# Relu linear attention, layer normalisation and a top-2 mixture of experts

A Trainium2 kernel in raw Bass, and a series of changes to it. Each change is traced through the code, then its result is given.

The kernel runs 8 batches of 512 tokens through an attention phase, routes every token to two of eight experts, and finishes with an expert phase and a last normalisation. `batches` calls the `attention(b, prev, cur)` of the tensor, scalar and vector engines so that body `b` builds keys, queries, `gram` and `mix` for batch `b` while it finishes outputs and routing for batch `b - 1`; body 0 has only the current part and body 8 only the previous part. For the attention phase, fp32 operands are split into a high part, written by the scalar engine, and a low remainder, written by the vector or GpSimd engine, and `three` multiplies them on the tensor engine into PSUM tensors such as `psA`, `psG` and `psO`. The engines are ordered by semaphores, whose waits in the attention phase are mostly counts per batch, such as 4 `k_l`, 2 `g_l`, 2 `m_l` and 24 `route`, and `Steps` counts the vector engine's own dependent chains.

## The inputs

The reference program's inputs, by name, type and shape:

~~~text
L0_attn_x: float32 [8, 512, 128]
L0_attn_W_qkv: float32 [128, 3072]
L0_attn_W_f: float32 [64, 64]
L0_attn_b_f: float32 [64]
L0_attn_W_out: float32 [1024, 128]
L0_attn_b_out: float32 [128]
L0_ffn_gate_w: float32 [8, 128]
L0_ffn_w1: float32 [512, 8, 128]
L0_ffn_b1: float32 [8, 512]
L0_ffn_w2: float32 [128, 8, 512]
L0_ffn_b2: float32 [8, 128]
~~~

## The kernel

This version passes the check below. Parts that the changes do not touch are left out, as marked.

~~~python
from contextlib import ExitStack
import numpy as np
import concourse.bass as bass
from concourse import mybir
ALU = mybir.AluOpType
ACT = mybir.ActivationFunctionType
AX_X = mybir.AxisListType.X
F32 = mybir.dt.float32
F32R = mybir.dt.float32r
BF16 = mybir.dt.bfloat16
I32 = mybir.dt.int32
U32 = mybir.dt.uint32
ds = bass.ds
P = 128
D = 128
B, S = 8, 512
N = B * S
TILES = S // P
H, DH = 16, 64
HD = H * DH
CH = HD // P
E, F = 8, 512
FC = F // P
TOPK = 2
BLK = 256
NBLK = (N * TOPK + E * (BLK - 1)) // BLK
REGION = N + BLK
ROW = D + 4
FILL = 4
XS_ROWS = E * REGION + 1024
NOWHERE = E * REGION
LN_EPS = 1e-5
NORM_EPS = 1e-6
RSQRT_SEED = float(0x5F3759DF)
SLOTS = 6
PARTS_AT = (0, 4, 6)
W1_ROW = F + FC
_C = {}
# ... lines 39 to 43 left out
C_COLS = _at
def shape_constants():
    c = np.zeros((P, C_COLS), np.float32)
    def put(name, value):
        lo, hi = _C[name]
        value = np.asarray(value, np.float32).reshape(-1, hi - lo)
        c[:len(value) if len(value) > 1 else P, lo:hi] = value
# ... lines 51 to 64 left out
def program(nc, x, xT, wqkvT, wf, bf, wout, bout, gwT, w1, w2, b2, consts, out):
    ctx = ExitStack()
    with ctx:
        def sb(name, shape, dt=F32):
            return ctx.enter_context(nc.sbuf_tensor(name, shape, dt))
        def pb(name, shape, dt=F32):
            return ctx.enter_context(nc.psum_tensor(name, shape, dt))
        def sem(name):
            return ctx.enter_context(nc.semaphore(name))
        xs = nc.dram_tensor("expert_rows", [XS_ROWS, ROW], F32, kind="Internal").ap()
        ys = nc.dram_tensor("expert_results", [TOPK * N, D], F32, kind="Internal").ap()
        b2p = nc.dram_tensor("b2_parts", [3, S + E * D], BF16, kind="Internal").ap()
        cst = sb("cst", [P, C_COLS])
        def con(name, rows=P):
            lo, hi = _C[name]
            return cst[0:rows, lo:hi]
# ... lines 81 to 181 left out
        N_STEPS, LN_STEPS, ST_STEPS, ROUTE_STEPS = 7, 15, 2 * TILES, 24
        TOP_AT, HOT_AT = 10, 13
        class Steps:
            def __init__(self, eng, which, done):
                self.eng, self.which, self.n = eng, which, done
            def __call__(self, ins):
                ins.then_inc(self.which, 1)
                self.n = self.n + 1
            def wait(self):
                self.eng.wait_ge(self.which, self.n)
        def wait_alone(eng, which, value):
            eng.wait_ge(which, value)
            eng.nop(nofuse=True)
        def batches(eng, body):
            body(0, False, True)
            body(1, True, True)
            with eng.Fori(2, B) as b:
                body(b, True, True)
            body(B, True, False)
        def blocks(eng, body):
            for u in range(SLOTS):
                body(u, u, 0)
            with eng.Fori(1, NBLK // SLOTS) as i:
                for u in range(SLOTS):
                    body(SLOTS * i + u, u, i)
            for u in range(NBLK % SLOTS):
                body(NBLK // SLOTS * SLOTS + u, u, NBLK // SLOTS)
        def earlier(n, u, i, back):
            return n - back, (u - back) % SLOTS, i - (u < back)
        last_blocks = [(n, n % SLOTS, n // SLOTS) for n in (NBLK - 2, NBLK - 1)]
        def later(n, least):
            return not isinstance(n, int) or n >= least
        def groups(body):
            for h in range(2):
                for j in range(4):
                    body(h, j, 4 * h + j)
        block = ctx.enter_context(nc.Block())
        @block.sync
        def _(sp):
            sp.wait_ge(cleared, 2)
            sp.dma_start(wqkvT_sb, wqkvT.rearrange("(c p) d -> p c d", p=P)).then_inc(in_fold, 16)
            for r in (0, DH):
                sp.dma_start(wfd[r:r + DH, r:r + DH], wf).then_inc(in_fold, 16)
            wout_v = wout.rearrange("(c a p) n -> a p c n", a=2, p=DH)
            for a in range(2):
                sp.dma_start(woutd[DH * a:DH * a + DH, :, a, :], wout_v[a]).then_inc(in_fold, 16)
            x_v = x.rearrange("(t p) d -> p t d", p=P)
            sp.dma_start(xT_raw[:, 0:S], xT[:, 0:S]).then_inc(in_x0, 16)
            sp.dma_start(x_raw[:, 0:TILES, :], x_v[:, 0:TILES, :]).then_inc(in_x0, 16)
            sp.dma_start(xT_raw[:, S:N], xT[:, S:]).then_inc(in_x, 16)
            sp.dma_start(x_raw[:, TILES:, :], x_v[:, TILES:, :]).then_inc(in_x, 16)
            sp.wait_ge(zero_ready, 2)
            sp.dma_start(xs.rearrange("(p r f) c -> p r (f c)", p=P, f=FILL),
                         zeros[:, :, :].rearrange("p f c -> p (f c)")[:, None, :]
                         .broadcast_to([P, XS_ROWS // P // FILL, FILL * ROW])).then_inc(filled, 16)
            sp.wait_ge(b2_stored, 48)
            sp.wait_ge(table, 2)
            def load_weights(n, u):
                expert = sp.value_load(tabi[0:1, 0, ds(n, 1)], min_val=0, max_val=E - 1)
                sp.dma_start(w1_raw[u], w1[ds(expert, 1), :, :].rearrange("a p n -> (a p) n")).then_inc(e_w[u], 16)
                sp.dma_start(w2_raw[u][:, :, :], w2[ds(expert, 1), :, :].rearrange("a p (c n) -> (a p) c n", c=FC)).then_inc(e_v[u], 16)
                sp.dma_start(b2_row[u][:, :], b2p[:, ds(expert * D + S, D)]).then_inc(e_v[u], 16)
            def load_rows(n, u):
                first = sp.value_load(tabi[0:1, 1, ds(n, 1)], min_val=0, max_val=NOWHERE)
                sp.dma_start(xrow[u], xs[ds(first, BLK), :].rearrange("(c p) d -> p c d", p=P)).then_inc(e_x[u], 16)
            for u in range(SLOTS):
                load_weights(u, u)
            sp.wait_ge(scattered, 16 * TILES * TOPK * B)
            for u in range(SLOTS):
                load_rows(u, u)
            def load(n, u, i):
                if isinstance(n, int) and n < SLOTS:
                    return
                wait_alone(sp, e_down, n - SLOTS + 1)
                load_weights(n, u)
                wait_alone(sp, e_y, n - SLOTS + 1)
                wait_alone(sp, e_out[u], 32 * i)
                load_rows(n, u)
            blocks(sp, load)
            for u in range(SLOTS):
                sp.wait_ge(e_out[u], 32 * ((NBLK - u + SLOTS - 1) // SLOTS))
            ya_v = ys[0:N, :].rearrange("(t p) d -> p t d", p=P)
            yb_v = ys[N:2 * N, :].rearrange("(t p) d -> p t d", p=P)
            def fetch(h, j, g):
                at = slice(g * TILES, (g + 1) * TILES)
                if h:
                    sp.wait_ge(f_sum[j], h)
                sp.dma_start(ya[:, at, :], ya_v[:, at, :]).then_inc(f_in[j], 16)
                sp.dma_start(yb[:, at, :], yb_v[:, at, :]).then_inc(f_in[j], 16)
            groups(fetch)
        @block.gpsimd
        def _(pool):
# ... lines 274 to 276 left out
            def low(out_, full_, hi_):
                return pool.tensor_tensor(out_, full_, hi_.bitcast(F32), ALU.subtract)
            def scatter(b, prev, cur):
                if cur:
                    pool.wait_ge(x_h, b + 1)
                    low(x_lo[:, :, :], x_raw[:, ds(b * TILES, TILES), :], x_hi[:, :, :]).then_inc(x_l, 1)
                    pool.wait_ge(xT_h, b + 2)
                    low(xT_lo[:, :], xT_raw[:, ds((b + 1) * S, S)], xT_hi[:, :]).then_inc(xT_l, 1)
                if not prev:
                    return
                if isinstance(b, int) and b == 1:
                    pool.wait_ge(filled, 16)
                wait_alone(pool, route, ROUTE_STEPS * b)
# ... lines 290 to 296 left out
            def store(n, u, i):
                wait_alone(pool, e_y, n + 1)
                for c in range(2):
                    pool.indirect_dma_start(ys, bass.IndirectOffsetOnAxis(ap=xrow[u][:, c, D:D + 1].bitcast(I32), axis=0),
                                            yrow[u][:, c, :], None, bounds_check=TOPK * N - 1, oob_is_err=False).then_inc(e_out[u], 16)
            blocks(pool, store)
            def add(h, j, g):
                at = slice(g * TILES, (g + 1) * TILES)
                pool.wait_ge(f_in[j], 32 * (h + 1))
                pool.tensor_tensor(ya[:, at, :], ya[:, at, :], yb[:, at, :], ALU.add).then_inc(f_sum[j], 1)
            groups(add)
        @block.tensor
        def _(pe):
            mm = pe.matmul
            def three(outp, a_hi, a_lo, b_hi, b_lo, start=True, stop=True):
                mm(outp, a_hi, b_hi, start=start, stop=False)
                mm(outp, a_hi, b_lo, start=False, stop=False)
                return mm(outp, a_lo, b_hi, start=False, stop=stop)
# ... lines 315 to 328 left out
            pe.wait_ge(cast, 9)
            pe.wait_ge(bf_in, 48)
            pe.wait_ge(gwc_ready, 1)
            pe.wait_ge(fold_lo, 4)
            def attention(b, prev, cur):
                def spread(c):
                    if c == 0:
                        pe.wait_ge(n_step, N_STEPS * b)
                        pe.wait_ge(g_l, 2 * b)
                    if c >= 2:
                        pe.wait_ge(qn_done, CH * (b - 1) + c - 1)
                    mm(psG[:, c % 2, :], sel_b[:, c, :], rT[:, :], start=True, stop=True).then_inc(bc_pe, 1)
                def output(c):
                    if c == 0:
                        pe.wait_ge(m_l, 2 * b)
                        pe.wait_ge(route, ROUTE_STEPS * (b - 1))
                    pe.wait_ge(qn_l, CH * (b - 1) + c + 1)
                    three(psO[:, :], m_hi[:, c, :], m_lo[:, c, :], qn_hi[:, c % 2, :], qn_lo[:, c % 2, :],
                          start=c == 0, stop=c == CH - 1).then_inc(o_pe, 1)
                def keys(t):
                    if t == 0:
                        pe.wait_ge(xT_l, b + 1)
                    if t < 2 and prev:
                        pe.wait_ge(m_l, 2 * b - 1 + t)
                    if t >= 2:
                        pe.wait_ge(k_l, TILES * b + t - 1)
                    at = slice(t * P, (t + 1) * P)
                    for h in range(2):
                        to = psA[:, t % 2, h * 512:(h + 1) * 512]
                        cols = slice(h * 512, (h + 1) * 512)
                        mm(to, ones_b[0:3, :], bf_rows[:, :], start=True, stop=False)
                        mm(to, xT_hi[:, at], wk_hi[:, cols], start=False, stop=False)
                        mm(to, xT_hi[:, at], wk_lo[:, cols], start=False, stop=False)
                        last = mm(to, xT_lo[:, at], wk_hi[:, cols], start=False, stop=True)
                    last.then_inc(k_pe, 1)
                def queries(i):
                    if i < 2:
                        pe.wait_ge(k_l, TILES * b + i + 3)
                    elif i == 2:
                        pe.wait_ge(q_done, CH // 2 * b + 2)
                    else:
                        pe.wait_ge(krow_done, b + 1)
                    for j in range(2):
                        c = 2 * i + j
                        at = slice(c * P, (c + 1) * P)
                        last = three(psA[:, (i + i // 2) % 2, j * 512:(j + 1) * 512], wq_hi[:, at], wq_lo[:, at], xT_hi[:, :], xT_lo[:, :])
                    last.then_inc(q_pe, 1)
                def logits():
                    pe.wait_ge(zT_done, b)
                    for j in range(TILES):
                        last = mm(psS_l[:, j, :], zT[:, j * P:(j + 1) * P], gwc[:, :], start=True, stop=True)
                    last.then_inc(l_pe, 1)
                    for j in range(TILES):
                        last = pe.transpose(psO_z[:, j, :], zT[:, j * P:(j + 1) * P], con("ident"))
                    last.then_inc(z_pe, 1)
                def ranks():
                    pe.wait_ge(x1_done, TILES * b)
                    pe.wait_ge(route, ROUTE_STEPS * (b - 1) + HOT_AT)
                    mm(psO_c[:, :, :], tri_b[:, :], hot_sum[:, :, :], start=True, stop=False)
                    for j in range(TILES):
                        last = mm(psO_c[:, j + 1:, :], ones_b[:, :], hot_sum[:, j:j + 1, :].broadcast_to([P, TILES - j, E]),
                                  start=False, stop=j == TILES - 1)
                    last.then_inc(c_pe, 1)
                def sums():
                    pe.wait_ge(q_done, CH // 2 * b + 1)
                    pe.wait_ge(k_l, TILES * (b + 1))
                    for h in range(2):
                        cols = slice(h * 512, (h + 1) * 512)
                        for t in range(TILES):
                            mm(psA_k[:, cols], ones_r[:, :], k_hi[:, t, cols], start=t == 0, stop=False)
                            last = mm(psA_k[:, cols], ones_r[:, :], k_lo[:, t, cols], start=False, stop=t == TILES - 1)
                    last.then_inc(ks_pe, 1)
                def turn_sums():
                    pe.wait_ge(krow_done, b + 1)
                    if prev:
                        pe.wait_ge(qn_done, CH * b)
                    for c in range(CH):
                        last = mm(psG_k[:, c, :], krow[0:1, c * P:(c + 1) * P], con("ones", 1)[:, 0:2], start=True, stop=True)
                    last.then_inc(ksT_pe, 1)
                def gram(h):
                    if h == 0:
                        pe.wait_ge(x_l, b + 1)
                    else:
                        pe.wait_ge(ks_done, b + 1)
                    cols = slice(h * 512, (h + 1) * 512)
                    for t in range(TILES):
                        last = three(psG[:, h, :], x_hi[:, t, :], x_lo[:, t, :], k_hi[:, t, cols], k_lo[:, t, cols],
                                     start=t == 0, stop=t == TILES - 1)
                    last.then_inc(g_pe, 1)
                def norms():
                    pe.wait_ge(ks_done, b + 1)
                    pe.wait_ge(q_done, CH // 2 * (b + 1))
                    if prev:
                        pe.wait_ge(route, ROUTE_STEPS * (b - 1) + 1)
                    for c in range(CH):
                        last = mm(psS[:, :], ksd[:, c, :, :].rearrange("p r h -> p (r h)"), q_act[:, c, :], start=c == 0, stop=c == CH - 1)
                    last.then_inc(n_pe, 1)
                def mix(half):
                    pe.wait_ge(g_l, 2 * b + half + 1)
                    for i in range(CH // 2):
                        c = half * CH // 2 + i
                        at, cols = slice(c * P, (c + 1) * P), slice(2 * c * D, 2 * (c + 1) * D)
                        last = three(psA[:, half, i * 256:(i + 1) * 256], g_hi[:, at], g_lo[:, at], vo_hi[:, cols], vo_lo[:, cols])
                    last.then_inc(m_pe, 1)
                if cur:
                    keys(0)
                    keys(1)
                if prev:
                    spread(0)
                    spread(1)
                for t in range(TILES):
                    if prev:
                        if 2 * t + 2 < CH:
                            spread(2 * t + 2)
                        output(2 * t)
                        if 2 * t + 3 < CH:
                            spread(2 * t + 3)
                        output(2 * t + 1)
                    if cur:
                        (keys if t < 2 else queries)((t + 2) % TILES)
                if cur:
                    sums()
                if prev:
                    logits()
                if cur:
                    queries(2)
                    turn_sums()
                    queries(3)
                    gram(0)
                    norms()
                if prev:
                    ranks()
                if cur:
                    gram(1)
                    mix(0)
                    mix(1)
            batches(pe, attention)
            def turn_rows(n, u, i):
                pe.wait_ge(e_x[u], 16 * i + 16)
                if later(n, 2):
                    pe.wait_ge(e_Tl, n - 1)
                for c in range(2):
                    last = pe.transpose(psX[u % 2][:, c * P:(c + 1) * P], xrow[u][:, c, 0:D], con("ident"))
                last.then_inc(e_T, 1)
            def first_layer(n, u, i):
                v = u % 2
                pe.wait_ge(e_Tl, n + 1)
                pe.wait_ge(e_wl, n + 1)
                if later(n, 2):
                    pe.wait_ge(e_gelu, FC * (n - 1))
                at = slice(v * BLK, (v + 1) * BLK)
                for c in range(FC):
                    w = slice(v * F + c * P, v * F + (c + 1) * P)
                    last = three(psH[v][:, c, :], wq_hi[:, w], wq_lo[:, w], xT_hi[:, at], xT_lo[:, at])
                    last.then_inc(e_up, 1)
            def second_layer(n, u, i):
                v = u % 2
                pe.wait_ge(e_v[u], 32 * i + 32)
                pe.wait_ge(e_gelu, FC * (n + 1))
                if later(n, 2):
                    pe.wait_ge(e_y, n - 1)
                for t in range(2):
                    mm(psY[v][:, t, :], ones_b[0:3, :], b2_row[u][:, :], start=True, stop=False)
                    for c in range(FC):
                        last = mm(psY[v][:, t, :], hT[v][:, c, t * P:(t + 1) * P], w2_raw[u][:, c, :], start=False, stop=c == FC - 1)
                last.then_inc(e_down, 1)
            def experts(n, u, i):
                turn_rows(n, u, i)
                if later(n, 1):
                    first_layer(*earlier(n, u, i, 1))
                if later(n, 2):
                    second_layer(*earlier(n, u, i, 2))
# ... lines 501 to 505 left out
        def _(act):
            def hi(out_, in_, func=ACT.Copy, **kw):
                return act.activation(out_, in_, func, **kw)
            act.dma_start(cst[:, :], consts).then_inc(in_c, 16)
            act.dma_start(bias_raw[:, 0:S].rearrange("p (h d) -> p h d", d=DH), bf[None, None, :].broadcast_to([1, S // DH, DH])).then_inc(in_bias, 16)
            act.dma_start(bias_raw[:, S:], b2).then_inc(in_bias, 16)
            act.dma_start(gw[:, :], gwT).then_inc(in_small, 16)
# ... lines 513 to 516 left out
            for i in range(3):
                act.dma_start(bf_rows[i:i + 1, :], bias_row[i][:, 0:S]).then_inc(bf_in, 16)
                act.dma_start(b2p[i:i + 1, :], bias_row[i]).then_inc(b2_stored, 16)
            folded = [(wq_hi[:, :], 0), (wk_hi[:, :], 1), (vo_hi[:, 0:1024], 0), (vo_hi[:, 1024:], 1)]
# ... lines 521 to 525 left out
            def attention(b, prev, cur):
                def out_hi(c):
                    act.wait_ge(qn_done, CH * (b - 1) + c + 1)
                    act.wait_ge(o_pe, CH * (b - 1) + max(c - 1, 0))
                    hi(qn_hi[:, c % 2, :], qn[:, c % 2, :]).then_inc(qn_h, 1)
                def key_hi(t):
                    act.wait_ge(k_pe, TILES * b + t + 1)
                    if t == 0:
                        act.wait_ge(g_pe, 2 * b)
                        act.wait_ge(ks_pe, b)
                    hi(k_hi[:, t, :], psA[:, t % 2, :], ACT.Relu).then_inc(k_h, 1)
                def query(i):
                    act.wait_ge(q_pe, CH // 2 * b + i + 1)
                    if prev:
                        act.wait_ge(n_pe, b)
                        act.wait_ge(qn_done, CH * (b - 1) + 2 * i + 2)
                    hi(q_act[:, 2 * i:2 * i + 2, :], psA[:, (i + i // 2) % 2, :].rearrange("p (c s) -> p c s", c=2), ACT.Relu,
                       bias=bf_col[:, 0:1]).then_inc(q_done, 1)
                if cur:
                    key_hi(0)
                    key_hi(1)
                for t in range(TILES):
                    if prev:
                        out_hi(2 * t)
                    if cur:
                        if t == 0 and not (isinstance(b, int) and b == 0):
                            act.wait_ge(in_x, 32)
                        if t in (1, 2):
                            key_hi(t + 1)
                        if t == 3:
                            query(0)
                    if prev:
                        out_hi(2 * t + 1)
                if cur:
                    query(1)
                    act.wait_ge(g_pe, 2 * b)
                    hi(x_hi[:, :, :], x_raw[:, ds(b * TILES, TILES), :]).then_inc(x_h, 1)
                    act.wait_ge(ks_pe, b + 1)
                    if prev:
                        act.wait_ge(ksT_pe, b)
                    hi(krow[:, :], psA_k[0:1, :]).then_inc(krow_done, 1)
                    query(2)
                    query(3)
                if prev:
                    act.wait_ge(ln_step, LN_STEPS * b)
                    for j in range(TILES):
                        act.activation(x1[:, ds((b - 1) * TILES + j, 1), :], psO_z[:, j:j + 1, :], ACT.Identity,
                                       bias=ln[:, 3, j:j + 1], scale=ln[:, 1, j:j + 1]).then_inc(x1_done, 1)
                    act.wait_ge(route, ROUTE_STEPS * (b - 1) + TOP_AT)
                    act.activation(tope[:, :, :], topd[:, :, :], ACT.Exp).then_inc(exp_done, 1)
                if cur:
                    if isinstance(b, int) and b == 0:
                        act.wait_ge(in_x, 32)
                    act.wait_ge(q_pe, CH // 2 * (b + 1))
                    hi(xT_hi[:, :], xT_raw[:, ds((b + 1) * S, S)]).then_inc(xT_h, 1)
# ... lines 581 to 585 left out
                    for h in range(2):
# ... lines 587 to 590 left out
                        for a in range(2):
                            r = slice(DH * a, DH * (a + 1))
                            hi(m_hi[r, h * CH // 2:(h + 1) * CH // 2, :], m_v[r, :, a, :]).then_inc(m_h, 1)
            batches(act, attention)
            act.wait_ge(xT_l, B + 1)
            def gelu(n, u, i):
                v = u % 2
                act.wait_ge(e_w[u], 16 * i + 16)
                for c in range(FC):
                    act.wait_ge(e_up, FC * n + c // 2 * 2 + 2)
                    if c == 0 and later(n, 2):
                        act.wait_ge(e_down, n - 1)
                    act.activation(hT[v][:, c, :], psH[v][:, c, :], ACT.Gelu_apprx_tanh,
                                   bias=w1_raw[u][:, F + c:F + c + 1]).then_inc(e_gelu, 1)
            def experts(n, u, i):
                act.wait_ge(e_T, n + 1)
                if later(n, 2):
                    act.wait_ge(e_up, FC * (n - 1))
                v = u % 2
                hi(xT_hi[:, v * BLK:(v + 1) * BLK], psX[v]).then_inc(e_Th, 1)
                if later(n, 1):
                    gelu(*earlier(n, u, i, 1))
# ... lines 613 to 615 left out
            def finish(h, j, g):
                act.wait_ge(f_ln, LN_STEPS * (h + 1))
                for t in range(TILES):
                    at = slice(g * TILES + t, g * TILES + t + 1)
                    col = slice(j * TILES + t, j * TILES + t + 1)
                    act.activation(yb[:, at, :], x1[:, at, :], ACT.Identity,
                                   bias=ln[:, 3, col], scale=ln[:, 1, col]).then_inc(f_norm, 1)
                act.wait_ge(f_norm, TILES * (g + 1))
                at = slice(g * TILES, (g + 1) * TILES)
                act.dma_start(out_v[:, at, :], yb[:, at, :]).then_inc(f_out[j], 16)
# ... lines 626 to 629 left out
        def _(dve):
            def lo(out_, full_, hi_):
                return dve.tensor_tensor(out_, full_, hi_.bitcast(F32), ALU.subtract)
            def norm_steps(step, cols):
                v, y, t, nb = (ln[:, i, cols] for i in range(4))
                step(dve.tensor_scalar(v, mv[:, cols, 1], LN_EPS, None, ALU.add))
                step.wait()
                step(dve.tensor_scalar(y.bitcast(I32), v.bitcast(I32), -0.5, RSQRT_SEED, ALU.mult, ALU.add))
                for _ in range(3):
                    step.wait()
                    step(dve.tensor_tensor(t, v, y, ALU.mult))
                    step.wait()
                    step(dve.tensor_tensor(t, t, y, ALU.mult))
                    step.wait()
                    step(dve.tensor_scalar(t, t, -0.5, 1.5, ALU.mult, ALU.add))
                    step.wait()
                    step(dve.tensor_tensor(y, y, t, ALU.mult))
                step.wait()
                step(dve.scalar_tensor_tensor(nb, mv[:, cols, 0], -1.0, y, ALU.mult, ALU.mult))
            dve.memset(zeros[:, :, :], 0.0).then_inc(zero_ready, 1)
            dve.wait_ge(zero_ready, 1)
# ... lines 651 to 661 left out
            dve.wait_ge(in_bias, 32)
            step = Steps(dve, bias_step, 0)
            for i in range(3):
                step(dve.tensor_copy(bias_row[i], bias_raw[:, :]))
# ... lines 666 to 674 left out
            dve.wait_ge(b2_stored, 48)
            dve.wait_ge(bf_in, 48)
            dve.wait_ge(mean_pe, 1)
            dve.wait_ge(in_small, 64)
            dve.scalar_tensor_tensor(gwc[:, :], psS[:, 0:E], -1.0 / D, gw[:, :], ALU.mult, ALU.add).then_inc(gwc_ready, 1)
            def attention(b, prev, cur):
                def normalise(c):
                    dve.wait_ge(bc_pe, CH * (b - 1) + c + 1)
                    dve.wait_ge(qn_l, CH * (b - 1) + max(c - 1, 0))
                    dve.tensor_tensor(qn[:, c % 2, :], q_act[:, c, :], psG[:, c % 2, :], ALU.mult).then_inc(qn_done, 1)
                def out_lo(c):
                    dve.wait_ge(qn_h, CH * (b - 1) + c + 1)
                    lo(qn_lo[:, c % 2, :], qn[:, c % 2, :], qn_hi[:, c % 2, :]).then_inc(qn_l, 1)
                def key_lo(t):
                    dve.wait_ge(k_h, TILES * b + t + 1)
                    dve.scalar_tensor_tensor(k_lo[:, t, :], psA[:, t % 2, :], 0.0, k_hi[:, t, :].bitcast(F32),
                                             ALU.max, ALU.subtract).then_inc(k_l, 1)
                step = Steps(dve, route, ROUTE_STEPS * (b - 1))
                def choose():
                    dve.wait_ge(l_pe, b)
                    step(dve.tensor_tensor(logit[:, :, :], psS_l, ln[:, 1, 0:TILES][:, :, None].broadcast_to([P, TILES, E]), ALU.mult))
                    wait_alone(dve, step.which, step.n)
                    for j in range(TILES):
                        step(dve.max(top[:, j, :], logit[:, j, :]))
                    wait_alone(dve, step.which, step.n)
                    for j in range(TILES):
                        step(dve.max_index(topi[:, j, :], top[:, j, :], logit[:, j, :]))
                    step(dve.tensor_tensor(topd[:, :, :], top[:, :, :], top[:, :, 0:1].broadcast_to([P, TILES, 8]), ALU.subtract))
                    step.wait()
                    step(dve.tensor_copy(topf[:, :, :], topi[:, :, 0:TOPK]))
                    step.wait()
                    step(dve.tensor_tensor(hot[:, :, :, :].rearrange("p t k e -> p (t k) e"),
                                           con("iota")[:, None, :].broadcast_to([P, TILES * TOPK, E]),
                                           topf[:, :, :].rearrange("p t k -> p (t k)")[:, :, None].broadcast_to([P, TILES * TOPK, E]),
                                           ALU.is_equal))
                    step.wait()
                    step(dve.tensor_tensor(hot_sum[:, 0:TILES, :], hot[:, :, 0, :], hot[:, :, 1, :], ALU.add))
                    dve.wait_ge(exp_done, b)
                    step(dve.tensor_reduce(den[:, 0, :], tope[:, :, :], AX_X, ALU.add))
                    step.wait()
                    step(dve.reciprocal(den[:, 1, :], den[:, 0, :]))
                    step.wait()
                    dve.wait_ge(scattered, 16 * TILES * TOPK * (b - 1))
                    step(dve.tensor_tensor(rows[:, :, :, D + 1], tope[:, :, 0:TOPK],
                                           den[:, 1, :][:, :, None].broadcast_to([P, TILES, TOPK]), ALU.mult))
                    step(dve.tensor_copy(rows[:, :, :, D].bitcast(I32), dest[:, :, :]))
                    step.wait()
                    step(dve.tensor_scalar(dest[:, :, :], dest[:, :, :], float(S), None, ALU.add))
                    dve.wait_ge(x1_done, TILES * b)
                    step(dve.tensor_copy(rows[:, :, :, 0:D],
                                         x1[:, ds((b - 1) * TILES, TILES), :][:, :, None, :].broadcast_to([P, TILES, TOPK, D])))
                def place():
                    dve.wait_ge(c_pe, b)
                    step(dve.tensor_tensor(rank[:, :, :], psO_c[:, 0:TILES, :], base[:, None, :].broadcast_to([P, TILES, E]), ALU.add))
                    step.wait()
                    step(dve.tensor_tensor(base[:, :], base[:, :], psO_c[:, TILES, :], ALU.add))
                    step(dve.tensor_tensor(picked[:, :, :, :], hot[:, :, :, :],
                                           rank[:, :, None, :].broadcast_to([P, TILES, TOPK, E]), ALU.mult))
                    step.wait()
                    step(dve.tensor_reduce(posf[:, :, :], picked[:, :, :, :], AX_X, ALU.add))
                    step.wait()
                    step(dve.tensor_copy(pos[:, :, :], posf[:, :, :]))
                if cur:
                    key_lo(0)
                if prev:
                    normalise(0)
                    normalise(1)
                for t in range(TILES):
                    if prev:
                        out_lo(2 * t)
                        if 2 * t + 2 < CH:
                            normalise(2 * t + 2)
                    if cur and t + 1 < TILES:
                        key_lo(t + 1)
                    if prev:
                        out_lo(2 * t + 1)
                        if 2 * t + 3 < CH:
                            normalise(2 * t + 3)
                if prev:
                    dve.wait_ge(o_pe, CH * b)
                    dve.scalar_tensor_tensor(zT[:, :], psO[:, :], bout_col[:, 0:1], xT_raw[:, ds((b - 1) * S, S)],
                                             ALU.add, ALU.add).then_inc(zT_done, 1)
                    dve.wait_ge(z_pe, b)
                    st = Steps(dve, st_step, ST_STEPS * (b - 1))
                    for j in range(TILES):
                        st(dve.bn_stats(stats[:, j, :], psO_z[:, j, :]))
                    wait_alone(dve, st.which, st.n)
                    for j in range(TILES):
                        st(dve.bn_aggr(mv[:, j, :], stats[:, j, :]))
                    st.wait()
                if cur:
                    dve.wait_ge(ksT_pe, b + 1)
                    dve.wait_ge(n_pe, b)
                    dve.tensor_tensor(ksd[:, :, :, :], con("mask").rearrange("p (c h) -> p c h", h=H)[:, :, None, :].broadcast_to([P, CH, P // H, H]),
                                      psG_k[:, :, 0:1][:, :, :, None].broadcast_to([P, CH, P // H, H]), ALU.mult).then_inc(ks_done, 1)
                if prev:
                    norm_steps(Steps(dve, ln_step, LN_STEPS * (b - 1)), slice(0, TILES))
                    dve.wait_ge(ln_step, LN_STEPS * b)
                    choose()
                def gram_lo(h):
                    cols = slice(h * 512, (h + 1) * 512)
                    dve.wait_ge(g_h, 2 * b + h + 1)
                    lo(g_lo[:, cols], psG[:, h, :], g_hi[:, cols]).then_inc(g_l, 1)
                def mixed_lo(h):
                    m_v = psA[:, h, :].rearrange("p (c a d) -> p c a d", c=CH // 2, a=2)
                    dve.wait_ge(m_h, 4 * b + 2 * h + 2)
                    for a in range(2):
                        r, cs = slice(DH * a, DH * (a + 1)), slice(h * CH // 2, (h + 1) * CH // 2)
                        lo(m_lo[r, cs, :], m_v[r, :, a, :], m_hi[r, cs, :]).then_inc((m_l0, m_l)[a], 1)
                if cur:
                    gram_lo(0)
                    dve.wait_ge(n_pe, b + 1)
                    ns = Steps(dve, n_step, N_STEPS * b)
                    ns(dve.tensor_scalar(rn[:, 0, :], psS[:, :], NORM_EPS, None, ALU.add))
                if prev:
                    place()
                if cur:
                    ns.wait()
                    for h in range(2):
                        half = slice(h * S // 2, (h + 1) * S // 2)
                        ns(dve.reciprocal(rn[:, 1, half], rn[:, 0, half]))
                        if h == 0:
                            gram_lo(1)
                    mixed_lo(0)
                    mixed_lo(1)
                    ns.wait()
                    r1, r2 = slice(PARTS_AT[1] * H, P), slice(PARTS_AT[2] * H, P)
                    ns(dve.tensor_copy(rT[:, :], rn[:, 1, :]))
                    ns.wait()
                    ns(dve.tensor_tensor(rn[r1, 0, :], rn[r1, 1, :], rT[r1, :], ALU.subtract))
                    ns.wait()
                    ns(dve.tensor_copy(rT[r1, :], rn[r1, 0, :]))
                    ns.wait()
                    ns(dve.tensor_tensor(rT[r2, :], rn[r2, 0, :], rT[r2, :], ALU.subtract))
            batches(dve, attention)
            first_ = con("first", 1)
            dve.wait_ge(route, ROUTE_STEPS * B)
            tb = Steps(dve, tab_step, 0)
            tb(dve.tensor_tensor(cnt[:, 0, :], base[0:1, :], first_, ALU.subtract))
            tb.wait()
            tb(dve.tensor_tensor(full[:, :, :], cnt[:, 0, :][:, :, None].broadcast_to([1, E, 16]),
                                 con("step", 1).rearrange("p (e s) -> p e s", e=E), ALU.is_gt))
            tb.wait()
            tb(dve.tensor_reduce(cnt[:, 1, :], full[:, :, :], AX_X, ALU.add))
            tb.wait()
            tb(dve.tensor_tensor(upto_n[:, :, :], con("upto", 1).rearrange("p (a e) -> p a e", a=E),
                                 cnt[:, 1:2, :].broadcast_to([1, E, E]), ALU.mult))
            tb.wait()
            tb(dve.tensor_reduce(cnt[:, 2, :], upto_n[:, :, :], AX_X, ALU.add))
            tb.wait()
            tb(dve.tensor_tensor(past[:, 0, :, :], cnt[:, 2:3, :].broadcast_to([1, NBLK, E]),
                                 con("block", 1)[:, :, None].broadcast_to([1, NBLK, E]), ALU.is_le))
            tb.wait()
            tb(dve.tensor_reduce(tab[:, 0, :], past[:, 0, :, :], AX_X, ALU.add))
            tb(dve.tensor_tensor(past[:, 1, :, :], past[:, 0, :, :], cnt[:, 1:2, :].broadcast_to([1, NBLK, E]), ALU.mult))
            tb.wait()
            tb(dve.tensor_reduce(tab[:, 1, :], past[:, 1, :, :], AX_X, ALU.add))
            tb.wait()
            tb(dve.tensor_tensor(tab[:, 2, :], con("block", 1), tab[:, 1, :], ALU.subtract))
            tb.wait()
            tb(dve.tensor_scalar(tab[:, 3, :], tab[:, 2, :], float(BLK), None, ALU.mult))
            tb.wait()
            tb(dve.scalar_tensor_tensor(tab[:, 4, :], tab[:, 0, :], float(REGION), tab[:, 3, :], ALU.mult, ALU.add))
            tb.wait()
            dve.tensor_scalar(tabi[:, 0, :], tab[:, 0, :], float(E - 1), None, ALU.min).then_inc(table, 1)
            dve.tensor_scalar(tabi[:, 1, :], tab[:, 4, :], float(NOWHERE), None, ALU.min).then_inc(table, 1)
            def result(n, u, i):
                v = u % 2
                dve.wait_ge(e_down, n + 1)
                if later(n, SLOTS):
                    dve.wait_ge(e_out[u], 32 * i)
                dve.tensor_scalar(yrow[u][:, 0, :], psY[v][:, 0, :], xrow[u][:, 0, D + 1:D + 2], None, ALU.mult).then_inc(e_y0, 1)
                dve.tensor_scalar(yrow[u][:, 1, :], psY[v][:, 1, :], xrow[u][:, 1, D + 1:D + 2], None, ALU.mult).then_inc(e_y, 1)
            def experts(n, u, i):
                v = u % 2
                at, ws = slice(v * BLK, (v + 1) * BLK), slice(v * F, (v + 1) * F)
                dve.wait_ge(e_w[u], 16 * i + 16)
                if later(n, 2):
# ... lines 853 to 863 left out
            def add_and_measure(h, j, g):
# ... lines 865 to 872 left out
                if h and j == 0:
                    wait_alone(dve, f_ln, LN_STEPS)
                for t in range(TILES):
                    st(dve.bn_aggr(mv[:, j * TILES + t, :], stats[:, j * TILES + t, :]))
# ... lines 877 to 882 left out
def kernel(L0_attn_x, L0_attn_W_qkv, L0_attn_W_f, L0_attn_b_f, L0_attn_W_out, L0_attn_b_out,
# ... lines 884 to 886 left out
    def f(a):
        return np.ascontiguousarray(a)
# ... lines 889 to 899 left out
    args = {n: nc.dram_tensor(n, a.shape, mybir.dt.from_np(a.dtype), kind="ExternalInput").ap() for n, a in arrays.items()}
    out = nc.dram_tensor("out", (B, S, D), F32, kind="ExternalOutput").ap()
# ... lines 902 to 905 left out
~~~

## The check

Each version is built for the chip and then run in the instruction-level simulator with its race detector on. The run must end, and the outputs must be finite and agree with the reference within bounds. A version can fail by a data race (a PSUM bank conflict among them), a semaphore race, a deadlock, NaN or inf, wrong values, a read of memory that it has not written, or a refusal by the build. The simulator fills memory that was never written with NaN and refuses most reads of bytes that still belong to an earlier tile.

## Change 1, to the kernel above

~~~diff
--- before.py
+++ after.py
@@ -734,22 +734,21 @@
                     step(dve.tensor_reduce(posf[:, :, :], picked[:, :, :, :], AX_X, ALU.add))
                     step.wait()
                     step(dve.tensor_copy(pos[:, :, :], posf[:, :, :]))
-                if cur:
-                    key_lo(0)
                 if prev:
                     normalise(0)
                     normalise(1)
+                if cur and not prev:
+                    key_lo(0)
                 for t in range(TILES):
                     if prev:
-                        out_lo(2 * t)
-                        if 2 * t + 2 < CH:
-                            normalise(2 * t + 2)
+                        for c in (2 * t, 2 * t + 1):
+                            out_lo(c)
+                            if c + 2 < CH:
+                                normalise(c + 2)
+                            if cur and c == 0:
+                                key_lo(0)
                     if cur and t + 1 < TILES:
                         key_lo(t + 1)
-                    if prev:
-                        out_lo(2 * t + 1)
-                        if 2 * t + 3 < CH:
-                            normalise(2 * t + 3)
                 if prev:
                     dve.wait_ge(o_pe, CH * b)
                     dve.scalar_tensor_tensor(zT[:, :], psO[:, :], bout_col[:, 0:1], xT_raw[:, ds((b - 1) * S, S)],
~~~

The change makes the vector engine run `key_lo(0)` after `normalise(2)` when a previous batch exists, and each later `key_lo(t + 1)` after both `out_lo` calls of its turn. Two things are to be checked: whether `out_lo(2 * t + 1)` can get its `qn_h` count without a `k_l` increment now queued behind it, and whether `key_lo(0)` still runs exactly once per current batch, the first included.

On the scalar engine, which raises `qn_h`, `out_hi(1)` stands behind `key_hi(0)` and `key_hi(1)`, `out_hi(3)` behind `key_hi(2)`, `out_hi(5)` behind `key_hi(3)` and `out_hi(7)` behind `query(0)`. The first two need `keys(0)` and `keys(1)`, which wait on no `k_l`. The others need `keys(2)`, `keys(3)` and `queries(0)`, which wait for 1, 2 and 3 `k_l` of the batch. The vector engine has issued 2 `key_lo` calls before `out_lo(3)`, 3 before `out_lo(5)` and 4 before `out_lo(7)`. The `output` calls ahead of those matmuls need `qn_l` 2, 4 and 6, from `out_lo` calls already passed. Every count comes from in front of its waiter.

In body 0 `prev` is False, and `if cur and not prev:` issues `key_lo(0)`. In bodies 1 to 7 the test `if cur and c == 0:` holds once, in turn 0. Body 8 has `cur` False and issues none. With `key_lo(1)` to `key_lo(3)` from the turns, `k_l` rises by 4 per batch, which is what `sums` counts with `TILES * (b + 1)`.

Verdict: it passes the check.

Result: the version passed the check.

## Change 2, on top of change 1

~~~diff
--- before.py
+++ after.py
@@ -231,6 +231,7 @@
             sp.dma_start(xT_raw[:, S:N], xT[:, S:]).then_inc(in_x, 16)
             sp.dma_start(x_raw[:, TILES:, :], x_v[:, TILES:, :]).then_inc(in_x, 16)
             sp.wait_ge(zero_ready, 2)
+            sp.wait_ge(bf_in, 48)
             sp.dma_start(xs.rearrange("(p r f) c -> p r (f c)", p=P, f=FILL),
                          zeros[:, :, :].rearrange("p f c -> p (f c)")[:, None, :]
                          .broadcast_to([P, XS_ROWS // P // FILL, FILL * ROW])).then_inc(filled, 16)
@@ -430,15 +431,18 @@
                         at, cols = slice(c * P, (c + 1) * P), slice(2 * c * D, 2 * (c + 1) * D)
                         last = three(psA[:, half, i * 256:(i + 1) * 256], g_hi[:, at], g_lo[:, at], vo_hi[:, cols], vo_lo[:, cols])
                     last.then_inc(m_pe, 1)
-                if cur:
-                    keys(0)
-                    keys(1)
                 if prev:
                     spread(0)
                     spread(1)
+                if cur:
+                    keys(0)
+                if prev:
+                    spread(2)
+                if cur:
+                    keys(1)
                 for t in range(TILES):
                     if prev:
-                        if 2 * t + 2 < CH:
+                        if 2 < 2 * t + 2 < CH:
                             spread(2 * t + 2)
                         output(2 * t)
                         if 2 * t + 3 < CH:
@@ -446,19 +450,18 @@
                         output(2 * t + 1)
                     if cur:
                         (keys if t < 2 else queries)((t + 2) % TILES)
-                if cur:
-                    sums()
                 if prev:
                     logits()
                 if cur:
+                    sums()
                     queries(2)
                     turn_sums()
                     queries(3)
-                    gram(0)
                     norms()
                 if prev:
                     ranks()
                 if cur:
+                    gram(0)
                     gram(1)
                     mix(0)
                     mix(1)
@@ -543,19 +546,15 @@
                        bias=bf_col[:, 0:1]).then_inc(q_done, 1)
                 if cur:
                     key_hi(0)
-                    key_hi(1)
                 for t in range(TILES):
                     if prev:
                         out_hi(2 * t)
+                        out_hi(2 * t + 1)
                     if cur:
-                        if t == 0 and not (isinstance(b, int) and b == 0):
-                            act.wait_ge(in_x, 32)
-                        if t in (1, 2):
+                        if t + 1 < TILES:
                             key_hi(t + 1)
-                        if t == 3:
+                        else:
                             query(0)
-                    if prev:
-                        out_hi(2 * t + 1)
                 if cur:
                     query(1)
                     act.wait_ge(g_pe, 2 * b)
@@ -691,8 +690,6 @@
                                              ALU.max, ALU.subtract).then_inc(k_l, 1)
                 step = Steps(dve, route, ROUTE_STEPS * (b - 1))
                 def choose():
-                    dve.wait_ge(l_pe, b)
-                    step(dve.tensor_tensor(logit[:, :, :], psS_l, ln[:, 1, 0:TILES][:, :, None].broadcast_to([P, TILES, E]), ALU.mult))
                     wait_alone(dve, step.which, step.n)
                     for j in range(TILES):
                         step(dve.max(top[:, j, :], logit[:, j, :]))
@@ -761,14 +758,17 @@
                     for j in range(TILES):
                         st(dve.bn_aggr(mv[:, j, :], stats[:, j, :]))
                     st.wait()
+                if prev:
+                    norm_steps(Steps(dve, ln_step, LN_STEPS * (b - 1)), slice(0, TILES))
+                    dve.wait_ge(ln_step, LN_STEPS * b)
+                    dve.wait_ge(l_pe, b)
+                    step(dve.tensor_tensor(logit[:, :, :], psS_l, ln[:, 1, 0:TILES][:, :, None].broadcast_to([P, TILES, E]), ALU.mult))
                 if cur:
                     dve.wait_ge(ksT_pe, b + 1)
                     dve.wait_ge(n_pe, b)
                     dve.tensor_tensor(ksd[:, :, :, :], con("mask").rearrange("p (c h) -> p c h", h=H)[:, :, None, :].broadcast_to([P, CH, P // H, H]),
                                       psG_k[:, :, 0:1][:, :, :, None].broadcast_to([P, CH, P // H, H]), ALU.mult).then_inc(ks_done, 1)
                 if prev:
-                    norm_steps(Steps(dve, ln_step, LN_STEPS * (b - 1)), slice(0, TILES))
-                    dve.wait_ge(ln_step, LN_STEPS * b)
                     choose()
                 def gram_lo(h):
                     cols = slice(h * 512, (h + 1) * 512)
@@ -781,7 +781,6 @@
                         r, cs = slice(DH * a, DH * (a + 1)), slice(h * CH // 2, (h + 1) * CH // 2)
                         lo(m_lo[r, cs, :], m_v[r, :, a, :], m_hi[r, cs, :]).then_inc((m_l0, m_l)[a], 1)
                 if cur:
-                    gram_lo(0)
                     dve.wait_ge(n_pe, b + 1)
                     ns = Steps(dve, n_step, N_STEPS * b)
                     ns(dve.tensor_scalar(rn[:, 0, :], psS[:, :], NORM_EPS, None, ALU.add))
@@ -793,18 +792,19 @@
                         half = slice(h * S // 2, (h + 1) * S // 2)
                         ns(dve.reciprocal(rn[:, 1, half], rn[:, 0, half]))
                         if h == 0:
-                            gram_lo(1)
-                    mixed_lo(0)
-                    mixed_lo(1)
+                            gram_lo(0)
                     ns.wait()
                     r1, r2 = slice(PARTS_AT[1] * H, P), slice(PARTS_AT[2] * H, P)
                     ns(dve.tensor_copy(rT[:, :], rn[:, 1, :]))
                     ns.wait()
                     ns(dve.tensor_tensor(rn[r1, 0, :], rn[r1, 1, :], rT[r1, :], ALU.subtract))
+                    gram_lo(1)
                     ns.wait()
                     ns(dve.tensor_copy(rT[r1, :], rn[r1, 0, :]))
                     ns.wait()
                     ns(dve.tensor_tensor(rT[r2, :], rn[r2, 0, :], rT[r2, :], ALU.subtract))
+                    mixed_lo(0)
+                    mixed_lo(1)
             batches(dve, attention)
             first_ = con("first", 1)
             dve.wait_ge(route, ROUTE_STEPS * B)
~~~

The change reorders attention work on three engines, moving `spread`, `logits`, `gram(0)`, `key_hi`, `norm_steps`, `gram_lo` and `mixed_lo`, drops an `in_x` wait and adds a `bf_in` wait. Two things are to be checked: whether the new orders of `spread`, `keys`, `key_hi`, `out_hi` and `logits` leave no circular wait, and whether the later `gram_lo` and `mixed_lo` finish reading `psG` and `psA` before either is overwritten.

The tensor engine now runs `spread(0)`, `spread(1)`, `keys(0)`, `spread(2)`, `keys(1)`. `spread(2)` needs `normalise(0)`, which needs `spread(0)`; the others wait on the previous body's work. `if 2 < 2 * t + 2 < CH:` skips only a repeat of `spread(2)`. `keys(2)`, `keys(3)` and `queries(0)` need `key_hi(0)`, `key_hi(1)` and `key_hi(2)`. The last two stand behind `out_hi(1)` and `out_hi(3)`, which need no tensor work of this body later than `spread(3)` and `output(1)`, both ahead of `keys(2)`. `logits` needs the eight `output` calls before it, and `sums` behind it needs `query(0)` and four `k_l`. No wait points forward. Body 0 still waits for `in_x` 32 ahead of later bodies.

Each batch keeps two `gram_lo` and two `mixed_lo` calls, the former first, so `mix(1)` gets `g_l` 2 of its batch before `mixed_lo(0)` waits. `psG` is next written by the following body's `spread(0)`, which waits for `g_l` at `2 * b`. The halves of `psA` are next written by `keys(0)` and `keys(1)`, which wait for the first and second `m_l` of that batch. Both reads are covered.

Verdict: it passes the check.

Result: the version passed the check.

## Change 3, on top of change 2

~~~diff
--- before.py
+++ after.py
@@ -546,15 +546,19 @@
                        bias=bf_col[:, 0:1]).then_inc(q_done, 1)
                 if cur:
                     key_hi(0)
+                    key_hi(1)
                 for t in range(TILES):
                     if prev:
                         out_hi(2 * t)
+                    if cur:
+                        if t == 0 and not (isinstance(b, int) and b == 0):
+                            act.wait_ge(in_x, 32)
+                        if t in (1, 2):
+                            key_hi(t + 1)
+                        if t == 3:
+                            query(0)
+                    if prev:
                         out_hi(2 * t + 1)
-                    if cur:
-                        if t + 1 < TILES:
-                            key_hi(t + 1)
-                        else:
-                            query(0)
                 if cur:
                     query(1)
                     act.wait_ge(g_pe, 2 * b)
~~~

The change makes the scalar engine run `key_hi(1)` before the loop, places later `key_hi` calls and `query(0)` between the two `out_hi` calls of a turn, and adds an `in_x` wait. Two things are to be checked: whether `key_hi(1)` can get its `k_pe` count before any `out_hi` has run, and whether each `out_lo(2 * t + 1)` gets its `qn_h` count without a later `key_lo`.

`key_hi(1)` needs the second `k_pe` of the batch, from `keys(1)`. The tensor engine puts `spread(0)`, `spread(1)`, `keys(0)` and `spread(2)` in front of it. `spread(2)` waits for `qn_done` 1 of the batch, raised by `normalise(0)`, which waits for `bc_pe` from `spread(0)` and for the previous batch's `qn_l`. `keys(0)` and `keys(1)` wait for `xT_l` and for `m_l` of the previous body. `key_hi(1)` therefore needs no `out_hi` of its own body.

In the loop `out_hi(1)` follows only `out_hi(0)` and the wait for `in_x` 32, already passed in body 0. `out_hi(3)`, `out_hi(5)` and `out_hi(7)` now stand behind `key_hi(2)`, `key_hi(3)` and `query(0)`, so behind `keys(2)`, `keys(3)` and `queries(0)`, which need 1, 2 and 3 `k_l`. On the vector engine `key_lo(0)` precedes `out_lo(1)`, `key_lo(1)` precedes `out_lo(2)` and `key_lo(2)` precedes `out_lo(4)`. The `output` calls in front of those matmuls need `qn_l` 2, 4 and 6, from `out_lo(1)`, `out_lo(3)` and `out_lo(5)`. Of the vector engine's own work, each `out_lo(2 * t + 1)` needs only what is queued before it.

Verdict: it passes the check.

Result: the version passed the check.
